# A change to a kernel

A Trainium2 kernel in raw Bass. Each change is traced through the code before it is run; then its result is given, and at the end why.

## The inputs

The reference program's inputs, by name, type and shape:

~~~text
x: float32 [1, 256, 256]
ctx_1024: float32 [1, 4096, 256]
fside_BxSxS2_0: float32 [1, 256, 4096]
mask_BxSxS2_ik1: int32 [1, 256, 4096]
mask_Bx1xS2_bf1: bool [1, 1, 4096]
L0_xattn_wq_k: float32 [256, 256]
L0_xattn_wq_b: float32 [256]
L0_xattn_wk_k: float32 [256, 256]
L0_xattn_wk_b: float32 [256]
L0_xattn_wv_k: float32 [256, 256]
L0_xattn_wv_b: float32 [256]
L0_xattn_wo_k: float32 [256, 256]
L0_xattn_wo_b: float32 [256]
L0_attn_Wq: float32 [256, 256]
L0_attn_Wk: float32 [256, 256]
L0_attn_Wv: float32 [256, 256]
L0_attn_Wo: float32 [256, 256]
L0_ffn_router_w: float32 [256, 8]
L0_ffn_router_b: float32 [8]
L0_ffn_expert_w: float32 [8, 256, 256]
L0_ffn_expert_b: float32 [8, 256]
L1_xattn_wq_kernel: float32 [256, 256]
L1_xattn_wq_bias: float32 [256]
L1_xattn_wk_kernel: float32 [256, 256]
L1_xattn_wk_bias: float32 [256]
L1_xattn_wv_kernel: float32 [256, 256]
L1_xattn_wv_bias: float32 [256]
L1_xattn_wo_kernel: float32 [256, 256]
L1_xattn_wo_bias: float32 [256]
L1_attn_g: float32 [1, 1, 256]
L1_attn_b: float32 [1, 1, 256]
L1_attn_w_qkv: float32 [256, 3072]
L1_attn_w_out: float32 [1024, 256]
L1_attn_b_out: float32 [256]
L1_ffn_Wg: float32 [8, 256]
L1_ffn_W1: float32 [8, 512, 256]
L1_ffn_W2: float32 [8, 256, 512]
L1_ffn_W3: float32 [8, 512, 256]
L2_xattn_Wk: float32 [256, 256]
L2_xattn_bk: float32 [256]
L2_xattn_Wv: float32 [256, 256]
L2_xattn_bv: float32 [256]
L2_xattn_Wq: float32 [256, 256]
L2_xattn_bq: float32 [256]
L2_xattn_Wo: float32 [256, 256]
L2_xattn_bo: float32 [256]
L2_attn_W1: float32 [256, 256]
L2_attn_b1: float32 [256]
L2_attn_W2: float32 [256, 256]
L2_attn_b2: float32 [256]
L2_attn_W3: float32 [256, 256]
L2_attn_b3: float32 [256]
L2_attn_W4: float32 [256, 256]
L2_attn_b4: float32 [256]
L2_ffn_Wg: float32 [8, 256, 256]
L2_ffn_Wu: float32 [8, 256, 256]
L2_ffn_Wd: float32 [8, 256, 256]
L2_ffn_Wr: float32 [256, 8]
L2_ffn_temperature: float32 [1]
L3_xattn_Wq: float32 [256, 256]
L3_xattn_bq: float32 [256]
L3_xattn_Wk: float32 [256, 256]
L3_xattn_bk: float32 [256]
L3_xattn_Wv: float32 [256, 256]
L3_xattn_bv: float32 [256]
L3_xattn_Wo: float32 [256, 256]
L3_xattn_bo: float32 [256]
L3_attn_gamma: float32 [256]
L3_attn_beta: float32 [256]
L3_attn_Wg: float32 [256, 256]
L3_attn_bg: float32 [256]
L3_attn_Wc: float32 [256, 256]
L3_attn_bc: float32 [256]
L3_ffn_w1: float32 [256, 1024]
L3_ffn_b1: float32 [1024]
L3_ffn_w2: float32 [1024, 256]
L3_ffn_b2: float32 [256]
~~~

## The kernel

This version passes the check below. Parts that the changes do not touch are left out, as marked.

~~~python
import math
from contextlib import ExitStack
import concourse.bass as bass
from concourse import mybir
F32 = mybir.dt.float32
BF16 = mybir.dt.bfloat16
F16 = mybir.dt.float16
I32 = mybir.dt.int32
U32 = mybir.dt.uint32
U8 = mybir.dt.uint8
ALU = mybir.AluOpType
ACT = mybir.ActivationFunctionType
AX = mybir.AxisListType
P = 128
D = 256
NT = 256
QT = NT // P
CT = D // P
KEYS = 4096
KT = KEYS // P
H = 16
HD = D // H
LAYERS = 4
CHUNK = 512
NCHUNK = KEYS // CHUNK
GROUP = 4
NGROUP = KT // GROUP
# ... lines 28 to 45 left out
K_PIECES = [(half, part, half * HROWS + row) for part, row in ((HIGH, 0), (HIGH, HD), (LOW, R_LOW)) for half in range(HALVES)]
Q_PIECES = [(slice(0, 2 * HD), half * HROWS) for half in range(HALVES)] + \
           [(slice(0, HD), half * HROWS + R_LOW) for half in range(HALVES)]
# ... lines 49 to 54 stand in the diff
MAX_UNIT = 4096.0
MASK_UNIT = 32768.0
EXPONENT = 0x7F800000
# ... lines 58 to 64 stand in the diff
    g, j = i // GROUP, i % GROUP
    return HKEYS // P * (j // 2) + 2 * GROUP_AT.index(g) + j % 2
def chunk_keys(j):
    n = NCHUNK // HALVES
    return (j + j // n) % HALVES, j % n * CHUNK
# ... lines 70 to 105 left out
        self.S = S
# ... lines 107 to 144 left out
def norm_dve(c, dve, S, src, dst, n=0):
# ... lines 146 to 156 left out
def norm_pool(c, pool, S, n=0):
# ... lines 158 to 180 left out
class Operands:
    def __init__(self, c, ctx):
        self.c = c
        self.kop = ctx.enter_context(c.nc.sbuf_tensor("kop", [P, UNROLL, HKEYS], F16))
        self.vraw = ctx.enter_context(c.nc.sbuf_tensor("vraw", [P, UNROLL, KT * HD], F32))
        self.S = Sems(c.nc, ctx, "ops")
    def load_piece(self, eng, l, h, piece):
        u = h % UNROLL
        if piece < len(K_PIECES):
            half, part, at = K_PIECES[piece]
            eng.dma_start(self.kop[at:at + HD, u, :],
                          self.c.kparts[l, part, HD * h:HD * (h + 1), half * HKEYS:(half + 1) * HKEYS])\
# ... lines 193 to 207 left out
class QueryParts:
    def __init__(self, c, l, qp):
        self.c, self.l, self.qp = c, l, qp
    def half(self, tile, mt):
        return tile[:, mt * NT:(mt + 1) * NT]
    def project(self, pe, S, banks):
        c = self.c
        for mt in range(CT):
            for ct in range(CT):
                ins = pe.matmul(c.ps[:, banks[mt], 0:NT], c.wq[:, ct, mt * P:(mt + 1) * P], c.xT[:, ct, :],
                                start=(ct == 0), stop=(ct == CT - 1))
            ins.then_inc(S("q_psum"), 1)
    def high(self, act, S, banks):
        c = self.c
        for mt in range(CT):
            act.wait_ge(S("q_psum"), mt + 1)
            act.activation(self.half(self.qp[:, HIGH, :], mt), c.ps[:, banks[mt], 0:NT], ACT.Identity,
                           bias=c.bq[:, self.l, mt:mt + 1]).then_inc(S("q_part0"), 1)
    def low(self, dve, S, banks):
        c = self.c
        for mt in range(CT):
            dve.wait_ge(S("q_part0"), mt + 1)
            dve.scalar_tensor_tensor(out=self.half(self.qp[:, LOW, :], mt), in0=c.ps[:, banks[mt], 0:NT],
                                     scalar=c.bq[:, self.l, mt:mt + 1],
                                     in1=self.half(self.qp[:, HIGH, :], mt),
                                     op0=ALU.add, op1=ALU.subtract).then_inc(S("q_part1"), 1)
    def clear_blind(self, dve, S, banks, whole, sighted):
        for mt in range(CT):
            dve.wait_ge(S("q_psum"), mt + 1)
            dve.scalar_tensor_tensor(out=self.half(whole, mt), in0=self.c.ps[:, banks[mt], 0:NT],
                                     scalar=self.c.bq[:, self.l, mt:mt + 1], in1=sighted[:, :],
                                     op0=ALU.add, op1=ALU.mult).then_inc(S("q_whole"), 1)
    def high_of(self, act, S, whole):
        for mt in range(CT):
            act.wait_ge(S("q_whole"), mt + 1)
            act.activation(self.half(self.qp[:, HIGH, :], mt), self.half(whole, mt), ACT.Copy).then_inc(S("q_part0"), 1)
    def low_of(self, dve, S, whole):
        for mt in range(CT):
            dve.wait_ge(S("q_part0"), mt + 1)
            dve.tensor_tensor(self.half(self.qp[:, LOW, :], mt), self.half(whole, mt), self.half(self.qp[:, HIGH, :], mt),
                              ALU.subtract).then_inc(S("q_part1"), 1)
    def store(self, sp, S):
        for part in range(PARTS):
            sp.wait_ge(S(f"q_part{part}"), CT)
            sp.dma_start(self.c.qparts.rearrange("(s t e) h q -> s (e h) t q", s=PARTS, t=CT)[part, :, :, :],
                         self.qp[:, part, :].rearrange("p (t q) -> p t q", t=CT)).then_inc(S("q_stored"), 16)
    def load_half(self, eng, S, half):
        eng.wait_ge(S("q_stored"), 16 * PARTS)
        self.c.ops.load_q(eng, self.c.ops.S("q_first"), slice(0, UNROLL), Q_PIECES[half::2])
    def load_rest(self, sp, S):
        self.c.ops.load_q(sp, self.c.ops.S("q_rest"), slice(UNROLL, H), Q_PIECES)
def project_context(c):
    nc = c.nc
    NK = CT * NCHUNK
    NV, VSLOTS = V_UNITS, 2
# ... lines 263 to 272 stand in the diff
    X_BANK, Q_BANKS = 2, (3, 6)
    COME = (0, 4, 1, 5, 2, 6, 3, 7)
    SPLIT_AT = {9: ("wk", 1), 11: ("wv", 1), 14: ("wk", 2), 17: ("wv", 2), 20: ("wk", 3), 23: ("wv", 3)}
    AT_V, AT_K, AT_Q, AT_BK, AT_BQ = (NCHUNK + i * LAYERS for i in (0, 1, 2, 3, 5))
# ... lines 277 to 294 stand in the diff
        totals = sb("totals", [P, SUMS], F32)
        exponents = sb("exponents", [P, 1 + 2 * LAYERS], F32)
        base = sb("base", [P, 1 + 2 * LAYERS], F32)
# ... lines 298 to 303 left out
        w_scale = {"wk": sb("wk_scale", [P, LAYERS], F32), "wv": sb("wv_scale", [P, LAYERS], F32)}
# ... lines 305 to 308 left out
        w32 = {"wk": staged[:, 0, :, :, :], "wv": staged[:, 1, :, :, :],
               "wq": c.ops.vraw[:, :, :].rearrange("p l (t n) -> p l t n", t=CT)}
        w_parts = {"wk": wkp, "wv": wvp}
        square_at = {"wv": AT_V, "wk": AT_K, "wq": AT_Q}
# ... lines 313 to 316 left out
        chunk_cols = lambda j: slice(j * CHUNK, (j + 1) * CHUNK)
        key_pieces = [m for b in (1, 0) for m in range(KT // 2) if m // 2 % 2 == b]
        def mask_piece(n):
            raw_i = raw[:, n % 2, :]
            if n < 2 * PIECES:
                t, at = n % QT, PIECE * (n // QT)
                cols = slice(at, at + PIECE)
                return c.a["mask"][t * P:(t + 1) * P, cols], raw_i, c.neg_q[:, t, cols]
            first = PIECE // NT * key_pieces[n - 2 * PIECES]
            tiles_k = slice(first, first + PIECE // NT)
            return (c.a["maskT"].rearrange("(k p) q -> p k q", p=P)[:, tiles_k, :],
                    raw_i.rearrange("p (k q) -> p k q", q=NT), c.neg_k[:, tiles_k, :])
        def factor_groups(l):
            return [g for b in (1, 0) for g in range(NGROUP) if g % 2 == b][2 * l:2 * l + 2]
# ... lines 331 to 336 left out
        def _(sp):
            def load_ctx(j):
                sp.dma_start(ctx32[:, :, chunk_cols(j)], ctx_v[:, :, chunk_cols(j)]).then_inc(S(f"ctx_loaded{j}"), 16)
# ... lines 340 to 344 left out
            sp.dma_start(c.wq[:, :, :], c.a["wq4"][0, :, :].rearrange("(t p) n -> p t n", p=P)).then_inc(S("wq_loaded"), 16)
            def load_mask(n):
                if n >= 2:
                    sp.wait_ge(S("mask_made"), n - 1)
                src, dst, _ = mask_piece(n)
                sp.dma_start(dst, src).then_inc(S(f"mask_loaded{n % 2}"), 16)
            def store_values(l, n):
                b = NV * l + n
                sp.wait_ge(S("v_staged"), KT * l + VB * (n + 1))
                sp.dma_start(vout[l, :, n, :, :, :], vst[:, b % VSLOTS, :, :, :])\
                  .then_inc(c.ops.S(f"v_stored{b % VSLOTS}"), 16)
            for n in range(NV):
                store_values(0, n)
            for l in range(LAYERS):
                for n in range(NK):
# ... lines 360 to 367 stand in the diff
                    if u == EARLY:
                        q.store(sp, S)
                    if u == 2 * EARLY:
                        sp.wait_ge(S("qop_set"), 1)
                        sp.dma_start(c.clear_rows, c.qop[R_MAX:R_LOW, :, :]).then_inc(S("clear_kept"), 16)
# ... lines 373 to 396 stand in the diff
        def _(pe):
            PRODUCTS = [(ct, one, other) for ct in range(CT) for one, other in ((HIGH, HIGH), (HIGH, LOW), (LOW, HIGH))]
            def key_unit(l, n):
                u, (mt, j) = NK * l + n, unit_at(n)
                if n == 0:
                    pe.wait_ge(S("wk_low"), l + 1)
                if l == 0 and mt == 0:
                    pe.wait_ge(S("ctx_low"), j + 1)
                if u >= 4:
                    pe.wait_ge(S("k_low"), u - 3)
                for i, (ct, w, k) in enumerate(PRODUCTS):
                    ins = pe.matmul(c.ps[:, K_BANKS[u % 4], :], wkp[:, l, w, ct, mt * P:(mt + 1) * P],
                                    ctxp[:, k, ct, chunk_cols(j)], start=(i == 0), stop=(i == len(PRODUCTS) - 1))
                ins.then_inc(S("k_psum"), 1)
            def value_unit(l, k):
# ... lines 412 to 417 left out
                if l == 0:
                    if k == 0:
                        pe.wait_ge(S("wv_in0"), 16)
                    pe.wait_ge(S(f"ctx_loaded{at // CHUNK}"), 16)
                    for ct in range(CT):
                        ins = pe.matmul(c.ps[:, V_BANKS[v % 4], 0:D], ctx32[:, ct, at:at + P], w32["wv"][:, 0, ct, :],
# ... lines 424 to 426 left out
                        ins = pe.matmul(c.ps[:, V_BANKS[v % 4], 0:D], ctxp[:, one, ct, at:at + P], wvp[:, l, w, ct, :],
                                        start=(i == 0), stop=(i == len(PRODUCTS) - 1))
                ins.then_inc(S("v_psum"), 1)
# ... lines 430 to 436 stand in the diff
                if k == SUM_AT:
                    sum_squares()
                value_unit(0, k)
            for l in range(LAYERS):
                for n in range(NK):
                    if NK * l + n == EARLY:
# ... lines 443 to 459 left out
        def _(act):
            def load_weights(name, layers):
                act.dma_start(w32[name][:, layers, :, :].rearrange("p l t n -> p (l t) n"),
                              c.a[f"{name}4"][layers, :, :].rearrange("l (t p) n -> p (l t) n", p=P))\
                   .then_inc(S(f"{name}_in{layers.start}"), 16)
            def square_weight(i, name, l):
                act.wait_ge(S(f"{name}_in{min(l, 1) if name == 'wv' else 0}"), 16)
                dump = ctxp[:, 0, :, :].rearrange("p t k -> p (t k)")[:, CT * D * i:CT * D * (i + 1)].bitcast(BF16)
                act.activation(dump.rearrange("p (t n) -> p t n", t=CT), w32[name][:, l, :, :], ACT.Square,
                               accum_out=squares[:, square_at[name] + l:square_at[name] + l + 1]).then_inc(S("squared"), 1)
            def square_context(j):
                act.wait_ge(S(f"ctx_loaded{j}"), 16)
                dump = c.neg_q[:, j // 4, CT * CHUNK * (j % 4):CT * CHUNK * (j % 4 + 1)]
                act.activation(dump.rearrange("p (t k) -> p t k", t=CT), ctx32[:, :, chunk_cols(j)], ACT.Square,
                               accum_out=squares[:, j:j + 1]).then_inc(S("squared"), 1)
            def weight_high(name, l):
                act.activation(w_parts[name][:, l, HIGH, :, :], w32[name][:, l, :, :], ACT.Copy,
                               scale=w_scale[name][:, l:l + 1]).then_inc(S(f"{name}_high"), 1)
            def context_high(j):
                act.activation(ctxp[:, HIGH, :, chunk_cols(j)], ctx32[:, :, chunk_cols(j)], ACT.Copy,
                               scale=ctx_scale[:, 0:1]).then_inc(S("ctx_high"), 1)
            def high(u):
# ... lines 482 to 506 stand in the diff
                context_high(j)
            act.wait_ge(S("bk_scaled"), 1)
            for u, (l, n) in enumerate(units):
# ... lines 510 to 514 left out
                    q.high(act, S, Q_BANKS)
                if u in SPLIT_AT:
                    weight_high(*SPLIT_AT[u])
# ... lines 518 to 527 stand in the diff
        @block.vector
        def _(dve):
            dve.wait_ge(S("x_loaded"), 16)
            norm_dve(c, dve, S, c.x, c.xn)
            def stage_values(l, first, n):
                if first == 0 and l == 0:
                    dve.wait_ge(S("bv_loaded"), 16)
                for k in range(first, first + n):
                    v, b = KT * l + k, NV * l + k // VB
                    dve.wait_ge(S("v_psum"), v + 1)
                    if k % VB == 0 and b >= VSLOTS:
                        dve.wait_ge(c.ops.S(f"v_stored{b % VSLOTS}"), 16 * (b // VSLOTS))
                    found = c.ps[:, V_BANKS[v % 4], 0:D].rearrange("p (h e) -> p h e", h=H)
                    bias = bv[:, l, :].rearrange("p (h e) -> p h e", h=H)
                    if l == 0:
                        dve.tensor_tensor(vst[:, b % VSLOTS, :, k % VB, :], found, bias, ALU.add).then_inc(S("v_staged"), 1)
                    else:
                        dve.scalar_tensor_tensor(out=vst[:, b % VSLOTS, :, k % VB, :], in0=found, scalar=v_back[:, l:l + 1],
                                                 in1=bias, op0=ALU.mult, op1=ALU.add).then_inc(S("v_staged"), 1)
            link = Chain(dve, S("bound_step"))
            k_bias, q_bias, k_bound, q_bound, inverse = (bound[:, i, :] for i in range(5))
            of_ctx, of_v, of_ratio = slice(0, 1), slice(1, 1 + LAYERS), slice(1 + LAYERS, 1 + 2 * LAYERS)
            def find_bounds():
# ... lines 551 to 556 left out
                dve.tensor_reduce(base[:, of_ctx], totals[:, 0:NCHUNK], AX.X, ALU.add).then_inc(S("bound_first"), 1)
# ... lines 558 to 561 left out
                dve.scalar_tensor_tensor(out=q_bound, in0=totals[:, AT_Q:AT_Q + LAYERS], scalar=float(D), in1=q_bias,
# ... lines 563 to 568 left out
            def set_scales():
# ... lines 570 to 572 left out
                dve.tensor_scalar(w_scale["wk"][:, :], power[:, of_ratio], power[:, of_ctx], PART_UNIT / CONTEXT_UNIT,
                                  ALU.mult, ALU.mult).then_inc(S("scales"), 1)
                dve.tensor_scalar(ctx_scale[:, :], unpower[:, of_ctx], CONTEXT_UNIT, None, ALU.mult).then_inc(S("scales"), 1)
                dve.tensor_scalar(w_scale["wv"][:, :], unpower[:, of_v], VALUE_UNIT, None, ALU.mult).then_inc(S("scales"), 1)
# ... lines 577 to 586 left out
            def weight_low(name, l):
                dve.wait_ge(S(f"{name}_high"), l + 1 if name == "wk" else l)
                dve.scalar_tensor_tensor(out=w_parts[name][:, l, LOW, :, :], in0=w32[name][:, l, :, :],
                                         scalar=w_scale[name][:, l:l + 1], in1=w_parts[name][:, l, HIGH, :, :],
                                         op0=ALU.mult, op1=ALU.subtract).then_inc(S(f"{name}_low"), 1)
            def context_low(j):
                dve.wait_ge(S("ctx_high"), j + 1)
# ... lines 594 to 600 stand in the diff
            stage_values(0, SUM_AT + 2, KT - SUM_AT - 2)
            dve.wait_ge(S("scales"), 3)
            dve.wait_ge(S("v_back"), 1)
            dve.wait_ge(S("bk_scaled"), 1)
            weight_low("wk", 0)
            for j in range(AHEAD):
                context_low(j)
            def find_blind(i):
                if i == 0:
                    dve.wait_ge(S("mask_made"), 2 * PIECES)
                if 0 <= i < 8:
                    dve.tensor_reduce(best_seen[:, i % QT, i // QT:i // QT + 1],
                                      c.neg_q[:, i % QT, KEYS // 4 * (i // QT):KEYS // 4 * (i // QT + 1)], AX.X, ALU.max)\
                       .then_inc(S("seen_read"), 1)
                if i == 8:
                    dve.wait_ge(S("seen_read"), 8)
                    dve.tensor_reduce(most_seen, best_seen, AX.X, ALU.max).then_inc(S("seen_read"), 1)
                    dve.wait_ge(S("seen_read"), 9)
                    dve.tensor_scalar(blind_q, most_seen, 0.5 * NEG, None, ALU.is_lt).then_inc(S("blind_found"), 1)
            def mask_factors(n):
                i = n // 2
                first = GROUP * (2 * (i // 2) + 1) + 2 * (i % 2)
                two = slice(first, first + 2)
                if n == 0:
                    dve.wait_ge(S("mask_made"), 3 * PIECES)
                    dve.wait_ge(S("blind_loaded"), 16)
                    dve.wait_ge(S("g_loaded"), 16 * 6)
                if n % 2 == 0:
                    if i > 0:
                        dve.wait_ge(S("g_masked"), i)
                    dve.scalar_tensor_tensor(out=kept, in0=c.neg_k[:, two, :], scalar=0.0,
                                             in1=blind.unsqueeze(1).to_broadcast((P, 2, NT)), op0=ALU.is_equal, op1=ALU.add)\
                       .then_inc(S("kept_found"), 1)
# ... lines 634 to 636 left out
            for l in range(LAYERS):
                for n in range(NK):
                    u = NK * l + n
# ... lines 640 to 644 left out
                    dve.scalar_tensor_tensor(out=kp[:, u % SLOTS, LOW, :], in0=c.ps[:, K_BANKS[u % 4], :],
                                             scalar=bk[:, l, unit_at(n)[0]:unit_at(n)[0] + 1],
                                             in1=kp[:, u % SLOTS, HIGH, :],
# ... lines 648 to 655 stand in the diff
                        mask_factors(n)
        @block.gpsimd
        def _(pool):
# ... lines 659 to 670 left out
            for at, tile, name in ((AT_BK, bk, "bk"), (AT_BQ, c.bq, "bias")):
                pool.wait_ge(S(f"{name}_loaded"), 16)
                pool.tensor_tensor(per_layer(squares, at), tile[:, :, :], tile[:, :, :], ALU.mult).then_inc(S("b_squared"), 1)
            pool.memset(c.qop[:, :, :], 0.0).then_inc(S("qop_set"), 1)
            pool.wait_ge(S("exponents_set"), 2)
            pool.wait_ge(S("base"), 1)
            pool.tensor_tensor(root[:, :], base[:, :], exponents[:, :], ALU.pow).then_inc(S("root"), 1)
            pool.wait_ge(S("wq_loaded"), 16)
# ... lines 679 to 685 stand in the diff
                    pool.wait_ge(S("wk_low"), LAYERS)
                    pool.wait_ge(S("wv_low"), LAYERS - 1)
                _, src, dst = mask_piece(n)
                pool.tensor_scalar(dst, src, -1.0, -NEG, ALU.add, ALU.mult).then_inc(S("mask_made"), 1)
                pool.wait_ge(S("mask_made"), n + 1)
                if n < 2 * PIECES and n % 4 == 1:
                    u = n // 4
                    pool.memset(c.ops.kop[:, u, :], MAX_UNIT).then_inc(S("kop_ones"), 1)
                    pool.wait_ge(S("kop_ones"), u + 1)
                if n == CLEAR_AT:
# ... lines 696 to 698 left out
                    pool.wait_ge(c.ops.S("q_first"), Q_DONE)
                    pool.wait_ge(c.ops.S("q_rest"), Q_DONE)
# ... lines 701 to 720 left out
def queries(c, l, ctx):
    S = Sems(c.nc, ctx, f"q{l}")
    sb = lambda name, shape, dt: ctx.enter_context(c.nc.sbuf_tensor(f"{name}_q{l}", shape, dt))
    q = QueryParts(c, l, sb("qp", [P, PARTS, CT * NT], F16))
    warm = sb("warm", [P, 1], F32)
    unit_row = sb("unit_row", [1, NT], F16) if l == KEYED else None
# ... lines 727 to 787 left out
def attend(c, l, by_query, weighted, ctx, asked, load_next):
    nc = c.nc
    SC = QT * NCHUNK
# ... lines 791 to 795 left out
    SUM_AT, TURN_AT = (1, 1) if weighted else (3, 4) if by_query else (3, 5)
# ... lines 797 to 799 left out
    ops, kop, qop, vraw = c.ops, c.ops.kop, c.qop, c.ops.vraw
    S = Sems(nc, ctx, f"att{l}")
    sb = lambda name, shape, dt: ctx.enter_context(nc.sbuf_tensor(f"{name}_a{l}", shape, dt))
# ... lines 803 to 808 left out
    mpart = sb("mpart", [P, 2, QT, P], F16)
    acc = sb("acc", [P, 2, NT], F32)
    rden = sb("rden", [P, 2, QT], F32)
    dump = sb("dump", [P, 1, CHUNK] if weighted else [P, 2, 2 * CHUNK], BF16) if by_query else None
    if weighted:
        below = sb("below", [P, 2, CHUNK], F32)
        part = sb("part", [P, 4, QT, NGROUP // 2], F32)
        scale = sb("scale", [P, 4, QT, NGROUP // 2], F32)
        product = sb("product", [P, QT, NGROUP // 2], F32)
        pairs = sb("pairs", [P, QT, NGROUP // 4], F32)
# ... lines 819 to 829 left out
    own = [g for g in range(NGROUP) if weighted and g not in SHARED]
    summed = lambda h, t, j: FIRST + SC // 2 * (h - 2) + len(own) * t + own.index(j) + 1
    shields = lambda n: len(SHIELD) * (n // NGROUP) + SHIELD.index(n % NGROUP)
    @stage.sync
    def _(sp):
        sp.dma_start(c.bo[:, :], c.a["bo4"][l:l + 1, :].to_broadcast((P, D))).then_inc(S("bias"), 16)
        sp.dma_start(c.wo[:, :, :], c.a["wo4"][l, :, :].rearrange("(t p) n -> p t n", p=P)).then_inc(S("wo"), 16)
        if l + 1 < LAYERS:
            if asked is not None:
                sp.wait_ge(asked.S("q_psum"), CT)
            sp.dma_start(c.wq[:, :, :], c.a["wq4"][l + 1, :, :].rearrange("(t p) n -> p t n", p=P))\
              .then_inc(S("wq"), 16)
# ... lines 842 to 847 stand in the diff
            ops.load(sp, l, h + UNROLL)
        if load_next is not None:
            load_next(sp)
    @stage.tensor
    def _(pe):
        slots = Count()
        def loaded(h):
            pe.wait_ge(ops.S(f"k_loaded{h % UNROLL}"), K_DONE * (H // UNROLL * l + h // UNROLL + 1))
            pe.wait_ge(ops.S("q_first" if h < UNROLL else "q_rest"), Q_DONE * (l + 1))
# ... lines 857 to 863 left out
        def by_queries(out, at):
            h, chunk = at // SC, at % SC
            t, j = chunk // NCHUNK, chunk % NCHUNK
            half, first = chunk_keys(j)
            rows = half_rows(half)
            return pe.matmul(out, qop[rows, h, t * P:(t + 1) * P], kop[rows, h % UNROLL, first:first + CHUNK],
                             start=True, stop=True)
        def by_keys(h, g):
            n = NGROUP * h + g
            if n < 2:
                pe.wait_ge(S("first_read"), last_first[st_order[n]] + 1)
            elif (n - 2) % NGROUP in SHIELD:
# ... lines 876 to 892 left out
        def sums(n):
            g = n % NGROUP
# ... lines 895 to 898 left out
        def values(n):
            h, g = n // NGROUP, n % NGROUP
            if g in SHARED:
                pe.wait_ge(S("weighted_pool"), len(SHARED) * h + SHARED.index(g) + 1)
            elif weighted:
                pe.wait_ge(S("weighted"), len(own) * h + own.index(g) + 1)
# ... lines 905 to 908 left out
            for j in range(GROUP):
                ins = pe.matmul(sums_out[32 * j:32 * j + 32, :], vop[:, h % 2, g * GROUP + j, :],
                                used[:, n % NP, j * NT:(j + 1) * NT], start=(g == 0 and not weighted),
                                stop=(g == NGROUP - 1), skip_group_check=True)
            ins.then_inc(S("pv_psum"), 1)
        def some_values(groups):
            for n in groups:
                if n % NGROUP == 0:
                    h = n // NGROUP
# ... lines 918 to 922 left out
                if weighted and n % NGROUP not in own:
# ... lines 924 to 945 left out
        for n in range(FIRST):
# ... lines 947 to 950 left out
            for i in range(2):
                ins = by_queries(first_banks[n % 3][:, i * CHUNK:(i + 1) * CHUNK], 2 * n + i)
# ... lines 953 to 955 left out
        for h in range(H):
            at, g, n = SC * h + AHEAD, 0, NGROUP * h - LAG
# ... lines 958 to 976 left out
        for n in range(NGROUP * H - LAG, NGROUP * H, 2):
# ... lines 978 to 982 left out
    def _(act):
        def place_max(h):
            act.wait_ge(S("max_turned"), h + 1)
            for half in range(HALVES):
                rows = slice(half * HROWS + R_MAX, half * HROWS + R_MASK)
                act.activation(qop[rows, h, :], turn_out[rows, :], ACT.Copy).then_inc(S("max_set"), 1)
        def read_sums(h):
            act.wait_ge(S("pv_psum"), NGROUP * (h + 1))
# ... lines 991 to 993 left out
        def sum_part(h, t, j, lowered, at):
            if h >= 4 and t == 0 and j == own[0]:
                act.wait_ge(S("gathered"), h - 3)
            act.activation(lowered, lowered, ACT.Exp, scale=-1.0, bias=best[:, h % 2, at:at + 1],
                           accum_out=part[:, h % 4, t, own.index(j):own.index(j) + 1]).then_inc(S("summed"), 1)
        def find_scale(h):
            act.wait_ge(S("max_found"), h + 1)
            least = best[:, h % 2, :].rearrange("p (t j two) -> p t j two", t=QT, two=2)
            for t in range(QT):
                act.activation(scale[:, h % 4, t, :], least[:, t, :, 0 if h < 2 else 1], ACT.Exp, scale=-1.0,
                               bias=nmax[:, h % 2, t:t + 1]).then_inc(S("scaled"), 1)
        if weighted:
            for n in range(FIRST):
                h, chunk = 2 * n // SC, 2 * n % SC
                act.wait_ge(S("first_read"), n + 1)
                sum_part(h, chunk // NCHUNK, chunk % NCHUNK + 1, used[:, n % NP, CHUNK:2 * CHUNK], chunk)
# ... lines 1010 to 1015 left out
        for h in range(H):
            at, g = SC * h + AHEAD, 0
            for step in ORDER:
                if step == "C":
                    last = at - 1
                    if last in slot_of and last % NCHUNK in own:
                        act.wait_ge(S("s_read"), slot_of[last] + 1)
                        hh, chunk = last // SC, last % SC
                        sum_part(hh, chunk // NCHUNK, chunk % NCHUNK, below[:, last // 2 % 2, :], chunk)
# ... lines 1025 to 1031 left out
                n = NGROUP * h + g
# ... lines 1033 to 1035 left out
                if g in SHIELD:
                    act.activation(prob[:, n % NP, :], st_bank(n), ACT.Relu, scale=-1.0).then_inc(S("bounded"), 1)
                    act.wait_ge(S("bounded"), shields(n) + 1)
                    act.activation(prob[:, n % NP, :], prob[:, n % NP, :], ACT.Exp, scale=-1.0 / SCORE_UNIT).then_inc(S("exp_done"), 1)
                else:
                    act.activation(prob[:, n % NP, :], st_bank(n), ACT.Exp, scale=1.0 / SCORE_UNIT).then_inc(S("exp_done"), 1)
                if g == SUM_AT and h > 0:
                    read_sums(h - 1)
                if g == SUM_AT and weighted and h + 1 < H:
# ... lines 1045 to 1050 left out
    def _(dve):
        slots, weighs = Count(), Count()
        def chunk_max(out, bank, t, j, width, k, sem, lowered=None):
            if weighted:
                dve.tensor_tensor_reduce(out=dump[:, 0, 0:width] if lowered is None else lowered, in0=bank,
                                         in1=c.neg_q[:, t, j * CHUNK:j * CHUNK + width], scale=-1.0 / SCORE_UNIT, scalar=3.0e38,
                                         op0=ALU.add, op1=ALU.min, accum_out=out).then_inc(sem, 1)
            elif by_query:
                dve.tensor_tensor_reduce(out=dump[:, k % 2, 0:width], in0=bank,
                                         in1=c.neg_q[:, t, j * CHUNK:j * CHUNK + width], scale=1.0, scalar=-3.0e38,
                                         op0=ALU.add, op1=ALU.max, accum_out=out).then_inc(sem, 1)
# ... lines 1062 to 1068 left out
        def weigh(n):
            g = n % NGROUP
# ... lines 1071 to 1091 left out
        for n in range(FIRST):
# ... lines 1093 to 1098 left out
            chunk_max(best[:, h, chunk:chunk + 1], first_banks[n % 3], chunk // NCHUNK, chunk % NCHUNK, 2 * CHUNK, n,
# ... lines 1100 to 1104 left out
        for h in range(H):
            at = SC * h + AHEAD
            for step in ORDER:
                if step == "C":
                    if at < SC * H:
# ... lines 1110 to 1117 left out
                        if chunk % NCHUNK in own:
                            lowered = below[:, at // 2 % 2, :]
                            if at >= AHEAD + 4:
                                dve.wait_ge(S("summed"), summed(at // SC, chunk // NCHUNK, chunk % NCHUNK) - 2)
                        chunk_max(best[:, at // SC % 2, chunk:chunk + 1], c.ps[:, k % RING, :], chunk // NCHUNK,
                                  chunk % NCHUNK, CHUNK, k, S("s_read"), lowered)
# ... lines 1124 to 1127 left out
                elif step == "W":
                    k = weighs.next()
                    if k > 0:
                        weigh(NGROUP * ((k - 1) // len(own)) + own[(k - 1) % len(own)])
                elif step == "F" and h > 0:
                    normalise(h - 1)
        if weighted:
            weigh(NGROUP * (H - 1) + own[-1])
        normalise(H - 1)
    @stage.gpsimd
    def _(pool):
# ... lines 1139 to 1152 left out
        def fill(h):
            u = h % UNROLL
            pool.wait_ge(ops.S(f"v_loaded{u}"), 16 * (H // UNROLL * l + h // UNROLL + 1))
            if h > 1:
                pool.wait_ge(S("pv_psum"), NGROUP * (h - 1))
            pool.tensor_copy(vop[:, h % 2, :, 0:HD], vraw[:, u, :].rearrange("p (k e) -> p k e", e=HD))\
                .then_inc(S("v_filled"), 1)
        def weigh(h, g):
            n = NGROUP * h + g
# ... lines 1162 to 1170 left out
        def gather(h):
# ... lines 1172 to 1174 left out
            gather_step(pool.tensor_tensor(product[:, :, :], part[:, h % 4, :, :], scale[:, h % 4, :, :], ALU.mult))
# ... lines 1176 to 1207 left out
        if l + 1 < LAYERS:
            pool.wait_ge(S("wq"), 16)
# ... lines 1210 to 1231 left out
    S = Sems(c.nc, ctx, f"o{l}")
# ... lines 1233 to 1252 left out
def turn_act(c, act, S, bank=0, n=0):
# ... lines 1254 to 1269 left out
        self.S = Sems(c.nc, ctx, "taylor_w")
        sb = lambda name, shape: ctx.enter_context(c.nc.sbuf_tensor(f"t_{name}", shape, F32))
        self.wq = sb("wq", [P, CT, 4 * P])
        self.wk = sb("wk", [P, CT, 4 * P])
        self.wv = sb("wv", [P, CT, D])
# ... lines 1275 to 1278 left out
def taylor(c, weights):
    nc = c.nc
    G = H // 4
    with ExitStack() as ctx:
        S = Sems(nc, ctx, "taylor")
        sb = lambda name, shape, dt: ctx.enter_context(nc.sbuf_tensor(f"t_{name}", shape, dt))
        wq, wk, wv, wo = weights.wq, weights.wk, weights.wv, weights.wo
# ... lines 1286 to 1303 left out
        def _(pe):
# ... lines 1305 to 1315 left out
            by_tokens_pe(c, pe, halves(c, 5), c.xT, wv, None).then_inc(S("v_psum"), 1)
            pe.wait_ge(S("q_ready"), 1)
            pe.wait_ge(S("k_ready"), 1)
            def scores(g):
                for j in range(4):
                    n = 4 * g + j
                    if n >= 4:
                        pe.wait_ge(S("squared"), n - 3)
# ... lines 1324 to 1364 left out
        def _(act):
# ... lines 1366 to 1371 left out
            for g in range(G):
                for j in range(4):
# ... lines 1374 to 1377 left out
                    act.activation(square[:, j, :], c.ps[:, 1 + j, 0:3 * P], ACT.Square, bias=c.ones[:, 0:1])\
                       .then_inc(S("squared"), 1)
# ... lines 1380 to 1384 left out
        def _(dve):
# ... lines 1386 to 1397 left out
            for g in range(G):
                for j in range(4):
                    n = 4 * g + j
                    dve.wait_ge(S("squared"), n + 1)
# ... lines 1402 to 1414 left out
        self.S = Sems(c.nc, ctx, "first_w")
        sb = lambda name, shape: ctx.enter_context(c.nc.sbuf_tensor(f"f_{name}", shape, F32))
# ... lines 1417 to 1427 left out
def first_expert(c, weights):
    nc = c.nc
    TURN_SHARE, ADD_BIAS = 3, 5
    with ExitStack() as ctx:
        S = Sems(nc, ctx, "first")
        sb = lambda name, shape, dt: ctx.enter_context(nc.sbuf_tensor(f"f_{name}", shape, dt))
# ... lines 1434 to 1442 left out
        share = sb("share", [P, QT, E], F32)
# ... lines 1444 to 1475 left out
        def _(act):
            turn_act(c, act, S)
            act.wait_ge(S("top_found"), 1)
            for t in range(QT):
                act.activation(ex[:, t, :], logits[:, t, :], ACT.Exp, bias=ntop[:, t:t + 1],
                               accum_out=total[:, t:t + 1]).then_inc(S("exp_done"), 1)
# ... lines 1482 to 1528 left out
def turn_scaled_act(c, act, S, scales, gb, bank=0):
# ... lines 1530 to 1543 left out
        self.S = Sems(c.nc, ctx, "frames_w")
# ... lines 1545 to 1555 left out
def frames(c, weights, load_next):
# ... lines 1557 to 1561 left out
    with ExitStack() as ctx:
        S = Sems(nc, ctx, "frames")
        sb = lambda name, shape, dt: ctx.enter_context(nc.sbuf_tensor(f"m_{name}", shape, dt))
# ... lines 1565 to 1695 left out
        def _(act):
            turn_scaled_act(c, act, S, weights.S("scales"), gb)
            def take_projected(n):
                act.wait_ge(S("qk_psum"), n + 1)
                k, m = n // (M // 2), 2 * (n % (M // 2))
                act.activation((qT, kT)[k][:, m:m + 2, :], c.ps[:, 1 + n % 4, :].rearrange("p (m n) -> p m n", n=NT),
                               ACT.Copy, scale=(DH ** -0.5, 1.0)[k]).then_inc(S("qk_read"), 1)
            def weigh(m):
# ... lines 1704 to 1706 left out
                for h in heads(m):
                    for t in range(QT):
                        act.activation(p[:, h % 4, cols[t]], s[:, h % 4, cols[t]], ACT.Exp, bias=ntop[:, h % 4, t:t + 1],
                                       accum_out=total[:, h % 4, t:t + 1]).then_inc(S("exp_done"), 1)
# ... lines 1711 to 1729 left out
        def _(dve):
# ... lines 1731 to 1735 left out
            def tops(m):
# ... lines 1737 to 1739 left out
                for h in heads(m):
                    for t in range(QT):
                        dve.tensor_tensor_reduce(out=s[:, h % 4, cols[t]], in0=c.ps[:, score_banks[m % 2][h % 2], cols[t]],
                                                 in1=mask[:, cols[t]], scale=1.0, scalar=-3.0e38, op0=ALU.add,
                                                 op1=ALU.max, accum_out=top[:, h % 4, t:t + 1]).then_inc(S("s_read"), 1)
# ... lines 1745 to 1846 left out
        self.S = Sems(c.nc, ctx, "choose")
        sb = lambda name, shape, dt: ctx.enter_context(c.nc.sbuf_tensor(f"e_{name}", shape, dt))
# ... lines 1849 to 1859 left out
def experts_choose(c, weights):
    nc = c.nc
    w1, S = weights.w1, weights.S
# ... lines 1863 to 1869 left out
    with ExitStack() as ctx:
        sb = lambda name, shape, dt: ctx.enter_context(nc.sbuf_tensor(f"e_{name}", shape, dt))
# ... lines 1872 to 1883 left out
        share = sb("share", [P, QT, E], F32)
# ... lines 1885 to 2045 left out
        self.S = Sems(c.nc, ctx, "plain_w")
        sb = lambda name, shape: ctx.enter_context(c.nc.sbuf_tensor(f"s_{name}", shape, F32))
# ... lines 2048 to 2058 left out
def plain_attention(c, weights):
    nc = c.nc
    SCALE = D ** -0.5
    with ExitStack() as ctx:
        S = Sems(nc, ctx, "plain")
        sb = lambda name, shape, dt: ctx.enter_context(nc.sbuf_tensor(f"s_{name}", shape, dt))
# ... lines 2065 to 2120 left out
        def _(act):
# ... lines 2122 to 2124 left out
            for m in range(CT):
                act.wait_ge(S("q_psum"), m + 1)
                act.activation(qT[:, m, :], c.ps[:, 1 + m, 0:NT], ACT.Identity, bias=bq[:, m:m + 1],
                               scale=SCALE).then_inc(S("q_ready"), 1)
            act.wait_ge(S("top_found"), 1)
            for t in range(QT):
                act.activation(p[:, t, :], c.ps[:, 6, t * NT:(t + 1) * NT], ACT.Exp, bias=ntop[:, t:t + 1],
                               accum_out=total[:, t:t + 1]).then_inc(S("exp_done"), 1)
# ... lines 2133 to 2164 left out
        self.S = Sems(c.nc, ctx, "zone_w")
        sb = lambda name, shape: ctx.enter_context(c.nc.sbuf_tensor(f"z_{name}", shape, F32))
# ... lines 2167 to 2175 left out
def zone_experts(c, weights):
# ... lines 2177 to 2180 left out
    with ExitStack() as ctx:
        S = Sems(nc, ctx, "zone")
        sb = lambda name, shape, dt: ctx.enter_context(nc.sbuf_tensor(f"z_{name}", shape, dt))
# ... lines 2184 to 2188 left out
        picked, second, share = te("picked"), te("second"), te("share")
# ... lines 2190 to 2211 left out
        def _(act):
# ... lines 2213 to 2215 left out
            act.activation(inh[:, :, :], c.ps[:, 7, 0:QT * E].rearrange("p (t e) -> p t e", t=QT), ACT.Sigmoid,
                           scale=temp[:, 0:1]).then_inc(S("inhibited"), 1)
            act.wait_ge(S("dist_found"), 1)
            act.activation(near[:, :, :], dist[:, :, :], ACT.Exp, scale=-1.0 / 0.1).then_inc(S("near_found"), 1)
            act.activation(fallback[:, :, :], dist[:, :, :], ACT.Exp, scale=-1.0 / 0.3).then_inc(S("near_found"), 1)
# ... lines 2221 to 2265 left out
        self.S = Sems(c.nc, ctx, "last_w")
        sb = lambda name, shape: ctx.enter_context(c.nc.sbuf_tensor(name, shape, F32))
# ... lines 2268 to 2275 left out
        a, S = self.c.a, self.S
# ... lines 2277 to 2284 left out
def recurrence(c, weights):
    nc = c.nc
    with ExitStack() as ctx:
        S = Sems(nc, ctx, "gru")
        sb = lambda name, shape, dt: ctx.enter_context(nc.sbuf_tensor(f"r_{name}", shape, dt))
# ... lines 2290 to 2318 left out
        def _(act):
# ... lines 2320 to 2322 left out
            for ct in range(CT):
                act.activation(c.xT[:, ct, :], c.ps[:, 0, ct * NT:(ct + 1) * NT], ACT.Identity,
                               scale=weights.r_gb[:, 0, ct:ct + 1], bias=weights.r_gb[:, 1, ct:ct + 1])\
# ... lines 2326 to 2370 left out
        S = Sems(nc, ctx, "ffn")
        sb = lambda name, shape, dt: ctx.enter_context(nc.sbuf_tensor(f"g_{name}", shape, dt))
# ... lines 2373 to 2413 left out
def program(nc, a, out, steps=None):
    ctx = ExitStack()
    with ctx:
        c = Core()
        c.nc, c.a = nc, a
        sb = lambda name, shape, dt: ctx.enter_context(nc.sbuf_tensor(name, shape, dt))
# ... lines 2420 to 2427 left out
        c.wq = sb("wq", [P, CT, D], F32)
# ... lines 2429 to 2444 left out
        c.kparts = nc.dram_tensor("kparts", (LAYERS, PARTS, D, KEYS), F16).ap()
# ... lines 2446 to 2449 left out
        c.ops = Operands(c, ctx)
# ... lines 2451 to 2498 left out
        S = Sems(nc, ctx, "end")
# ... lines 2500 to 2571 left out
~~~

## The check

Each version is built for the chip and then run in the instruction-level simulator with its race detector on. The run must end, and the outputs must be finite and agree with the reference within bounds. A version can fail by a data race, a semaphore race, a deadlock, NaN or inf, wrong values, a read of memory that it has not written, or a refusal by the build. The simulator fills memory that was never written with NaN and refuses most reads of bytes that still belong to an earlier tile. The race detector takes semaphore waits and drains, with what follows from them, as order. Queue order serves between TensorE's matmuls and transposes, except in the row-tile case below; on another engine it does not order a compute instruction's write after an earlier compute instruction's read, whatever the distance. It also counts as data races, when nothing orders them, two engines on one PSUM bank and 32-partition quadrant, reads included; two matmuls from different row tiles of one tiling mode into one bank and quadrant; and two Pool instructions in which different Q7 cores both read or both write the same 16 partitions, the cores being counted from each operand's start partition. A wait on an engine's compute instruction covers its earlier compute instructions. Most reads of SBUF or PSUM bytes last written under another tensor's name are refused, padding included.

## Change 1, to the kernel above

~~~diff
--- before.py
+++ after.py
@@ -49,6 +49,7 @@
 K_DONE = 16 * len(K_PIECES)
 Q_DONE = 16 * len(Q_PIECES)
 V_UNITS = 4
+K_SLOTS = 5
 PARTS = 2
 PART_UNIT = 32.0
 SCORE_UNIT = PART_UNIT * PART_UNIT
@@ -58,7 +59,7 @@
 CONTEXT_UNIT = 4096.0
 VALUE_UNIT = 256.0
 CONTEXT_SHARE = 1.0 / 64
-CLEAR_AT = 23
+CLEAR_AT = 25
 GROUP_AT = [0, 2, 1, 3, 4, 6, 5, 7]
 half_rows = lambda half: slice(half * HROWS, half * HROWS + R_ALL)
 def key_tile(i):
@@ -263,10 +264,11 @@
     VB = KT // NV
     PIECE = CHUNK
     PIECES = 2 * QT * KEYS // LAYERS // PIECE
-    FIND_AT = 1
+    FIND_AT = 28
+    G_AT = (14, 24, 34, 44)
     AHEAD = 3
     TURN = KT // NK
-    SLOTS = 5
+    SLOTS = K_SLOTS
     EARLY = 4
     SUM_AT = 6 * GROUP
     K_BANKS, V_BANKS = (0, 1, 4, 5), (2, 3, 6, 7)
@@ -277,18 +279,19 @@
     SUMS = NCHUNK + 7 * LAYERS
     units = [(l, n) for l in range(LAYERS) for n in range(NK)]
     unit_at = lambda n: (n % 4 // 2, 2 * (n // 4) + n % 2)
+    mask_at = {3 * n // 2 + 1 if n < 24 else 36 + 3 * (n - 24): n for n in range(32)}
     units_by = lambda slot, u: 16 * len([i for i in range(u) if i % VSLOTS == slot])
     stored_by = lambda slot, u: 16 * len([i for i in range(u) if i % SLOTS == slot])
     with ExitStack() as ctx:
         S = Sems(nc, ctx, "kv")
         sb = lambda name, shape, dt: ctx.enter_context(nc.sbuf_tensor(name, shape, dt))
         vst = sb("vst", [P, VSLOTS, H, VB, HD], F32)
+        kp = sb("kp", [P, SLOTS, PARTS, CHUNK], F16)
         ctxp = sb("ctxp", [P, PARTS, CT, KEYS], F16)
         wkp = sb("wkp", [P, LAYERS, PARTS, CT, D], F16)
         wvp = sb("wvp", [P, LAYERS, PARTS, CT, D], F16)
         bk = sb("bk", [P, LAYERS, CT], F32)
         bv = sb("bv", [P, LAYERS, D], F32)
-        kp = sb("kp", [P, SLOTS, PARTS, CHUNK], F16)
         raw = sb("raw", [P, 2, PIECE], I32)
         q = QueryParts(c, 0, sb("qp", [P, PARTS, CT * NT], F16))
         squares = sb("squares", [P, SUMS], F32)
@@ -360,8 +363,8 @@
                     u = NK * l + n
                     sp.wait_ge(S("k_low"), u + 1)
                     mt, j = unit_at(n)
-                    sp.dma_start(c.kparts[l, :, mt * P:(mt + 1) * P, chunk_cols(j)].rearrange("s p k -> p s k"), kp[:, u % SLOTS, :, :]).then_inc(S(f"k_stored{u % SLOTS}"), 16)
-                    if l == 2 and n == FIND_AT + 9:
+                    sp.dma_start(c.kparts[l, :, mt * P:(mt + 1) * P, chunk_cols(j)].rearrange("s p k -> p s k"), kp[:, u % SLOTS, :, :]).then_inc(c.ops.S(f"k_stored{u % SLOTS}"), 16)
+                    if u == FIND_AT + 9:
                         sp.wait_ge(S("blind_found"), 1)
                         for t in range(QT):
                             sp.dma_start(c.blind_row[t * P:(t + 1) * P, :], blind_q[:, t:t + 1]).then_inc(S("blind_stored"), 16)
@@ -373,24 +376,22 @@
                         q.load_half(sp, S, 0)
                         q.load_half(sp, S, 1)
                         q.load_rest(sp, S)
-                    if u % 2 == 1:
-                        load_mask(u // 2)
+                    if u in mask_at:
+                        load_mask(mask_at[u])
                     if l >= 2:
                         for i in range(2):
                             c.ops.load_piece(sp, 0, 2 * (l - 2) + n // (NK // 2), 2 * (n % (NK // 2)) + i)
                     if l > 0 and TURN * (n + 1) % VB == 0:
                         store_values(l, TURN * n // VB)
-                    if l == 2 and n == FIND_AT + 11:
+                    if u == FIND_AT + 12:
                         sp.wait_ge(S("blind_stored"), 16 * QT)
                         sp.dma_start(blind, c.blind_row.rearrange("n o -> o n").to_broadcast((P, NT))).then_inc(S("blind_loaded"), 16)
                 if l == 1:
                     for slot in range(SLOTS):
-                        sp.wait_ge(S(f"k_stored{slot}"), stored_by(slot, NK))
+                        sp.wait_ge(c.ops.S(f"k_stored{slot}"), stored_by(slot, NK))
                     for slot in range(VSLOTS):
                         sp.wait_ge(c.ops.S(f"v_stored{slot}"), units_by(slot, NV))
                     sp.wait_ge(S("kop_ones"), UNROLL)
-            for slot in range(SLOTS):
-                sp.wait_ge(S(f"k_stored{slot}"), stored_by(slot, NK * LAYERS))
             sp.wait_ge(S("g_loaded"), 16 * NGROUP)
             sp.wait_ge(S("clear_kept"), 16)
         @block.tensor
@@ -430,7 +431,8 @@
             def sum_squares():
                 pe.wait_ge(S("ones_set"), 1)
                 pe.wait_ge(S("b_squared"), 2)
-                pe.wait_ge(S("squared"), NCHUNK + 3 * LAYERS)
+                pe.wait_ge(S("squared"), NCHUNK + 2 * LAYERS)
+                pe.wait_ge(S("q_squared"), LAYERS)
                 pe.matmul(c.ps[:, 0, 0:SUMS], c.ones[:, 0:P], squares[:, :], start=True, stop=True)\
                   .then_inc(S("squares_summed"), 1)
             for k in range(KT):
@@ -482,25 +484,24 @@
                 l, n = units[u]
                 act.wait_ge(S("k_psum"), u + 1)
                 if u >= SLOTS:
-                    act.wait_ge(S(f"k_stored{u % SLOTS}"), 16 * (u // SLOTS))
+                    act.wait_ge(c.ops.S(f"k_stored{u % SLOTS}"), 16 * (u // SLOTS))
                 act.activation(kp[:, u % SLOTS, HIGH, :], c.ps[:, K_BANKS[u % 4], :], ACT.Identity,
                                bias=bk[:, l, unit_at(n)[0]:unit_at(n)[0] + 1]).then_inc(S("k_high"), 1)
             load_weights("wv", slice(0, 1))
             act.dma_start(bv[:, :, :].rearrange("p l n -> p (l n)"),
                           c.a["bv4"].rearrange("(o l) n -> o (l n)", o=1).to_broadcast((P, LAYERS * D))).then_inc(S("bv_loaded"), 16)
             act.dma_start(bk[:, :, :], c.a["bk4"]).then_inc(S("bk_loaded"), 16)
-            weights = [("wv", 0)] + [(name, l) for l in range(LAYERS) for name in ("wk", "wq")] + \
-                      [("wv", l) for l in range(1, LAYERS)]
+            weights = [("wv", 0)] + [("wk", l) for l in range(LAYERS)] + [("wv", l) for l in range(1, LAYERS)]
             load_weights("wk", slice(0, LAYERS))
+            load_weights("wv", slice(1, LAYERS))
             load_weights("wq", slice(0, LAYERS))
-            load_weights("wv", slice(1, LAYERS))
             for i, j in enumerate(COME):
                 square_context(j)
-                if i < 4:
-                    square_weight(i, *weights[i])
-            for i in range(4, len(weights)):
-                square_weight(i, *weights[i])
-            act.wait_ge(S("squared"), NCHUNK + 3 * LAYERS)
+                if i > 0 and i - 1 < len(weights):
+                    square_weight(i - 1, *weights[i - 1])
+            square_weight(len(weights) - 1, *weights[-1])
+            act.wait_ge(S("squared"), NCHUNK + 2 * LAYERS)
+            act.wait_ge(S("q_squared"), LAYERS)
             act.wait_ge(S("scales"), 3)
             weight_high("wk", 0)
             for j in range(2 * AHEAD):
@@ -518,10 +519,9 @@
                 high(u)
                 if u < NCHUNK - 2 * AHEAD:
                     context_high(2 * AHEAD + u)
-                if n == NK - 1:
-                    if l == 0:
-                        act.wait_ge(S("ctx_low"), NCHUNK)
-                    for g in factor_groups(l):
+                if u in G_AT:
+                    act.wait_ge(S("ctx_low"), NCHUNK)
+                    for g in factor_groups(G_AT.index(u)):
                         g_share = slice(GROUP * g, GROUP * (g + 1))
                         act.dma_start(c.gT[:, g_share, :], c.a["gT"].rearrange("(k p) q -> p k q", p=P)[:, g_share, :])\
                            .then_inc(S("g_loaded"), 16)
@@ -594,7 +594,18 @@
                 dve.scalar_tensor_tensor(out=ctxp[:, LOW, :, chunk_cols(j)], in0=ctx32[:, :, chunk_cols(j)],
                                          scalar=ctx_scale[:, 0:1], in1=ctxp[:, HIGH, :, chunk_cols(j)],
                                          op0=ALU.mult, op1=ALU.subtract).then_inc(S("ctx_low"), 1)
-            stage_values(0, 0, SUM_AT)
+            def square_queries(l):
+                if l == 0:
+                    dve.wait_ge(S("wq_in0"), 16)
+                dump = kp[:, l, :, :].rearrange("p s k -> p (s k)")[:, 0:CT * D].bitcast(BF16)
+                dve.tensor_tensor_reduce(out=dump, in0=w32["wq"][:, l, :, :].rearrange("p t n -> p (t n)"),
+                                         in1=w32["wq"][:, l, :, :].rearrange("p t n -> p (t n)"), scale=1.0, scalar=0.0,
+                                         op0=ALU.mult, op1=ALU.add, accum_out=squares[:, AT_Q + l:AT_Q + l + 1])\
+                   .then_inc(S("q_squared"), 1)
+            stage_values(0, 0, SUM_AT - LAYERS)
+            for l in range(LAYERS):
+                square_queries(l)
+                stage_values(0, SUM_AT - LAYERS + l, 1)
             find_bounds()
             stage_values(0, SUM_AT, 2)
             set_scales()
@@ -648,8 +659,7 @@
                                              op0=ALU.add, op1=ALU.subtract).then_inc(S("k_low"), 1)
                     if l == 0 and n % 2 == 1 and AHEAD + n // 2 < NCHUNK:
                         context_low(AHEAD + n // 2)
-                    if l == 2:
-                        find_blind(n - FIND_AT)
+                    find_blind(u - FIND_AT)
                     if l > 0:
                         stage_values(l, TURN * n, TURN)
                     if l == 3:
@@ -679,7 +689,7 @@
             pool.wait_ge(S("q_scale"), 1)
             pool.tensor_scalar(c.wq[:, :, :], c.wq[:, :, :], c.q_scale[:, 0:1], None, ALU.mult).then_inc(S("wq_scaled"), 1)
             fill_constants(c, pool, S)
-            pool.wait_ge(S("squared"), NCHUNK + 3 * LAYERS)
+            pool.wait_ge(S("squared"), NCHUNK + 2 * LAYERS)
             for n in range(LAYERS * PIECES):
                 pool.wait_ge(S(f"mask_loaded{n % 2}"), 16 * (n // 2 + 1))
                 if n == 2 * PIECES:
@@ -842,6 +852,9 @@
         if l == 0:
             for slot in range(2):
                 sp.wait_ge(ops.S(f"v_stored{slot}"), 16 * V_UNITS * LAYERS // 2)
+            units = LAYERS * CT * NCHUNK
+            for slot in range(K_SLOTS):
+                sp.wait_ge(ops.S(f"k_stored{slot}"), 16 * len(range(slot, units, K_SLOTS)))
         for h in range(H - UNROLL):
             sp.wait_ge(S("st_psum"), NGROUP * (h + 1))
             sp.wait_ge(S("v_filled"), h + 1)
~~~

### Trace

1. Hunks in diff order.
- Constants: `K_SLOTS = 5` added; `CLEAR_AT` 23→25; `FIND_AT` 1→28; `G_AT = (14, 24, 34, 44)`; `mask_at` maps unit to mask piece.
- `kp` is allocated right after `vst`, ahead of `ctxp`.
- sync: `k_stored` moves to `c.ops.S`; blind store at u 37, blind load at u 40; masks come from `mask_at`; the final waits on `k_stored` are removed.
- tensor: `sum_squares` waits on `squared` 16 and `q_squared` 4.
- scalar: wq squares leave the list, load order changes, gT loads (`g_loaded`) move to u in `G_AT`.
- vector: `square_queries` dumps into `kp`; `find_blind(u - FIND_AT)` is called for every unit.
- gpsimd: its `squared` wait becomes 16.
- attend sync: waits on `k_stored` at l == 0.

2. Squares count. `weights` holds 1 + 4 + 3 = 8 entries. The COME loop makes 8 context squares and weights 0..6 (i = 1..7); the trailing call makes entry 7. Total 16 = `NCHUNK + 2 * LAYERS`. The ctxp dump for entry 7 ends at element 512*8 = 4096 of 8192. Waits on `wk_in0`, `wv_in0` and `wv_in1` all have loads. The count closes.

3. `square_queries`. For l = 0..3, `kp[:, l, :, :]` flattens to 1024 F16, and 0:512 as BF16 matches the 512 elements of wq. Both inputs are the same SBUF region, so they share a quadrant; `accum_out` is an F32 column of `squares`, as in other uses of this instruction. Could ACT's first `kp` HIGH write overtake a dump? ACT executes `act.wait_ge(S("q_squared"), LAYERS)` before any `high(u)`, and the dump touches only the HIGH half. PE's read of `squares` follows its own `q_squared` wait. Vector's wq read is behind `wq_in0`.

4. Could that form a cycle? PE issues value units 0..23 before `sum_squares` at k = 24. Vector stages 0..19, then square 0, stage 20, up to square 3, stage 23. None of these needs the sum, and the wq load waits for nothing printed. No cycle arises.

5. Masks. `mask_at`: n=0→1, 1→2, 2→4, 15→23, 16→25, 23→35, 24→36, 31→57. Keys are distinct and below 64. `load_mask(18)` at u = 28 waits for `mask_made` 17, whose piece 16 waits for `wv_low` 3. ACT splits the last wv at u = 23, and with five slots ACT may run to u = 33 once unit 28 is stored. The vector line placing `weight_low` is left out (640 to 644), so its exact unit is not shown; a placement by 33 suffices. `kop_ones` 4 comes with n = 13, loaded at u = 20, before the l == 1 wait. The q-load placement before `CLEAR_AT` is partly left out.

6. Blind rows. `find_blind` i = 0 at u = 28 waits for `mask_made` 16, loaded by u = 23. i = 8 is u = 36; sync waits for `blind_found` at 37 and loads `blind` at 40. Negative i and i above 8 do nothing. The 48th unit's wait for `blind_loaded` is satisfiable.

7. gT loads. Is the context staging free at u = 14? `context_low(7)` is at n = 9 of layer 0, and ACT waits for `ctx_low` 8; layer-0 value matmuls precede key matmuls on PE and are covered by `k_psum`. The overwrite looks ordered, though the aliasing lines are left out.

8. What does the reader of gT wait for? Each visit to `G_AT` issues two DMAs with +16 on `g_loaded`:
- u = 14: groups 1, 3, total issued 32
- u = 24: groups 5, 7, total 64
- u = 34: groups 0, 2, total 96
- u = 44: groups 4, 6, total 128

Vector reaches `mask_factors(0)` at l == 3, u = 48, and executes `dve.wait_ge(S("g_loaded"), 16 * 6)`, that is 96. Before the change the last pair was issued at u = 63, after `high(63)`, which needs the store of unit 58 and so vector's `k_low` 59. Vector's 96 wait at u = 48 was already past, so exactly six loads could supply it.

9. Does anything now hold loads 7 and 8 back? ACT's u = 44 branch waits only for `ctx_low`, met long ago, and never for `g_loaded`. Vector's `k_low` for u = 48 needs ACT's `high(48)`, later than the u = 44 issue. So all eight DMAs are always issued before the 96 wait is reached. Could the queue give order? All are issued from ACT, but the Trainium skill's DMA page says completion is not FIFO per issuing engine: each of 16 DMA engines adds its own +1, and two DMAs in flight on one semaphore can fill each other's count. 96 of 128 can be reached from loads 7 and 8 with part of loads 1..6 missing.

10. Does another wait save it? `mask_made` 24 and `blind_loaded` come from other DMAs and Pool. The sync wait for `16 * NGROUP` is at the end of the stage, too late. No printed line waits for the first six loads before the last pair is issued. The masking step then reads odd groups whose landing is not proved, so a data race on gT accompanies the ambiguous wait.

11. `k_stored` move. Counts: slot 0 has 13 stores, `len(range(0, 64, 5))` = 13; slots 0..3 have 13 and slot 4 has 12, 64 in all. The l == 1 waits still cover layer 0 before pieces are loaded. Late stores may still read `kp` after the stage's tensors are released. `vst` already lives this way, but which tensor covers bytes 16384..26623 after it is in left-out lines, so this stays a possible later data race.

12. Weighing. The printed fault met first is in the projection stage: the unchanged wait for 96 on `g_loaded`, with eight unordered DMAs issued before it on every schedule. That is a wait different increments can meet. The gT data race is its consequence, and the `kp` reuse comes later and is uncertain. The forecast is a semaphore race on `g_loaded`.

Verdict before the run: it fails with a semaphore race (chance of passing: 12 in 100).

### Result

The version failed with a semaphore race.

~~~text
SemaphoreRace: DVE (I-2301) waits for semaphore $142 kv_g_loaded >= 96, which can be met by Activation (I-1727) (incremented it to 16), Activation (I-1728) (incremented it to 32), Activation (I-1763) (incremented it to 48), Activation (I-1764) (incremented it to 64), Activation (I-1796) (incremented it to 80), Activation (I-1797) (incremented it to 96) and also by Activation (I-1763) (incremented it to 48), Activation (I-1764) (incremented it to 64), Activation (I-1796) (incremented it to 80), Activation (I-1797) (incremented it to 96), Activation (I-1829) (incremented it to 112), Activation (I-1830) (incremented it to 128): on hardware the wait may pass after either.
~~~

## Trying a fix

Steps 8 to 10 found it: DVE (I-2301) asks `kv_g_loaded` for 96, while Activation's I-1829 and I-1830, the pair at unit 44, raise it to 128 and can stand in for I-1727 and I-1728. The repair must count all eight loads.

~~~diff
--- before.py
+++ after.py
@@ -636,5 +636,5 @@
                     dve.wait_ge(S("mask_made"), 3 * PIECES)
                     dve.wait_ge(S("blind_loaded"), 16)
-                    dve.wait_ge(S("g_loaded"), 16 * 6)
+                    dve.wait_ge(S("g_loaded"), 16 * NGROUP)
                 if n % 2 == 0:
                     if i > 0:
~~~

`16 * NGROUP` is 128, the sum of all eight increments, so no subset can meet the wait. Activation issues the last pair after `high(44)`, before Vector's unit 48 needs `high(48)`, and nothing before that issue depends on `mask_factors`, so no deadlock should follow. The remaining risk is a hidden fault: stores still reading `kp` when a later stage's tensor takes its bytes, or an order that rests on left-out lines. Chance of passing: 77 in 100.

The patched version passed the check.

The run confirms that a wait for all eight loads removes the semaphore race; the patched version was not run on a chip. The patch cures the fault but adds more order than needed. `kept` is made from the odd groups of `neg_k`; the lines that apply it to `c.gT` are left out. The wait for 96 already took in the loads of groups 0 and 2, so the patch adds a wait for those of groups 4 and 6, which Vector did not await at unit 48 in the version before the change. "The repair must count all eight loads" is false: a separate `g_loaded` semaphore per pair, with a wait for 32 on each pair that Vector needs, would also do. No other printed place needs mending.

## Why change 1 failed

The deciding rule is on the Trainium skill's DMA page: completion is not FIFO per issuing engine, and DMAs in flight on one semaphore can fill each other's count. Before the change, the issue of the last pair at unit 63 lay behind the wait, so only six loads could supply 96. On a chip the failing wait could pass with part of an odd group missing; the early issue makes that unlikely, and it was not run.

The trace in hindsight. The forecast was right. Steps 8 and 9 decided it and hold. The recount agrees on 16 squares, `load_mask(18)` at unit 28, 13 stores in slots 0 to 3 and 12 in slot 4, and bytes 16384 to 26623 for `kp`, counted from the start of `vst`. Steps 5, 7 and 11 leaned on left-out lines. The patched version keeps the `kp` move, the mask schedule and `square_queries` unchanged, so those doubts raise no objection from the checker. Step 11's possible race on `kp` is not reported there; that settles nothing about the chip.

To carry over. When DMA issues on a shared semaphore are moved earlier, count, for each wait, every increment that can arrive before the wait passes. If that total exceeds the awaited value, the wait no longer proves which loads landed, unless the later DMAs are issued only after a wait has shown that the earlier ones landed.
